# A change to a kernel

A Trainium2 kernel in raw Bass. Each change is traced through the code before it is run; then its result is given, and at the end why.

## The inputs

From the reference program:

~~~python
kernel_name = 'mk_xattn_ffn_d1_seqx_r4_1186a9'
~~~

The reference program's inputs, by name, type and shape:

~~~text
x: float32 [8, 256, 256]
ctx_1024: float32 [8, 77, 256]
mask_BxSxS2_ik1: int32 [8, 256, 77]
L0_xattn_gamma: float32 [256]
L0_xattn_beta: float32 [256]
L0_ffn_w_gate: float32 [256, 8]
L0_ffn_w_gate_up: float32 [8, 256, 2048]
L0_ffn_w_down: float32 [8, 1024, 256]
~~~

## The kernel

This version passes the check below. Parts that the changes do not touch are left out, as marked.

~~~python
from contextlib import ExitStack
import concourse.bass as bass
from concourse import mybir
F32 = mybir.dt.float32
F32R = mybir.dt.float32r
BF16 = mybir.dt.bfloat16
I32 = mybir.dt.int32
ALU = mybir.AluOpType
ACT = mybir.ActivationFunctionType
X = mybir.AxisListType.X
P = 128
NEG = -9e15
# ... lines 13 to 17 left out
def build(nc, x, ctx, mask, gamma, beta, w_gate, w_gate_up, w_down, out):
    B, S, D = x.shape
    T = ctx.shape[1]
    E, _, F2 = w_gate_up.shape
    F = F2 // 2
    KD = D // P
    TOK = B * S
    NT = TOK // P
    TPB = S // P
    HB, HT = B // 2, NT // 2
# ... lines 28 to 34 stand in the diff
    GU = KD * F2 // PIECE
# ... lines 36 to 49 stand in the diff
        def sem(name):
            return stack.enter_context(nc.semaphore(name))
        ident = sb("ident", [P, P])
        before = sb("before", [P, P], BF16)
        ones = sb("ones", [P, P], BF16)
        ones_f = sb("ones_f", [P, P])
        up_to = sb("up_to", [P, E, E])
        descend = sb("descend", [P, E])
        block_start = sb("block_start", [1, NBLK])
# ... lines 59 to 66 stand in the diff
        gamma_c = sb("gamma_c", [P, KD])
        beta_c = sb("beta_c", [P, KD])
        cap = sb("cap", [P, NT, T])
        ctxT = sb("ctxT", [P, B, KD, TE])
        logit = sb("logit", [P, NT, T])
        row_max = sb("row_max", [P, NT])
        row_sum = sb("row_sum", [P, NT])
        rows = sb("rows", [P, NT, DE])
        act = sb("act", [P, 2, HALF])
        gated = sb("gated", [P, 2, HALF])
        y_sb = sb("y_sb", [P, 2, D])
# ... lines 78 to 110 left out
        dinv = sb("dinv", [P, NT])
# ... lines 112 to 118 left out
        last_slot = sb("last_slot", [P, NT])
        both = sb("both", [P, NT])
        lower = sb("lower", [P, NT, E])
        two_sum = sb("two_sum", [P, NT])
# ... lines 123 to 154 stand in the diff
        ps_pT = [bank[i][0:T, 0:TPB * P].rearrange("p (j c) -> p j c", j=TPB) for i in (4, 5)]
        ps_att = [bank[i][:, 0:DE] for i in (6, 7)]
        ps_ctxT = [bank[i][:, 0:2 * KD * T].rearrange("p (b k t) -> p b k t", b=2, k=KD) for i in (2, 3)]
        ps_rank = bank[3][:, 0:NT * E]
        ps_count = bank[4][:, 0:E]
# ... lines 160 to 165 stand in the diff
        ps_tokT = bank[6][:, 0:KD * P]
        ps_y = bank[7]
        def grid(ap):
            return ap.rearrange("p (n e) -> p n e", e=E)
        def over_e(ap):
            return ap.unsqueeze(2).to_broadcast([P, NT, E])
# ... lines 172 to 175 left out
        def at(buf, t):
            return buf[:, bass.ds(t, 1), :].rearrange("p a d -> p (a d)")
        def one(buf, t):
            return buf[:, bass.ds(t, 1)]
# ... lines 180 to 185 left out
        raw_in = sem("raw_in")
        loading = sem("loading")
        const = sem("const")
# ... lines 189 to 195 stand in the diff
        cols_in = sem("cols_in")
        colsum_ps = sem("colsum_ps")
        centred_set = sem("centred_set")
# ... lines 199 to 201 left out
        ctxg_set = sem("ctxg_set")
        sums_ps = sem("sums_ps")
        sums_set = sem("sums_set")
# ... lines 205 to 211 stand in the diff
        ctxT_ps = sem("ctxT_ps")
        ctxT_set = sem("ctxT_set")
        q_set = sem("q_set")
# ... lines 215 to 236 left out
        x1_out = sem("x1_out")
        stats3 = sem("stats3")
        var3 = sem("var3")
        rstd3 = sem("rstd3")
        row_bias_set = sem("row_bias_set")
# ... lines 242 to 259 stand in the diff
        tokT_ps = sem("tokT_ps")
        tokT_hi_set = sem("tokT_hi_set")
        tokT_lo_set = sem("tokT_lo_set")
# ... lines 263 to 265 left out
        aT_ps = sem("aT_ps")
        aT_hi_set = sem("aT_hi_set")
        aT_lo_set = sem("aT_lo_set")
# ... lines 269 to 277 stand in the diff
        def later(b, n):
            return not isinstance(b, int) or b >= n
        def split_high(eng, c):
            eng.wait_ge(raw_in, 16 * (c + 1))
            eng.activation(w2[:, bass.ds(c % (2 * PIECES), 1), :, 0, :].rearrange("p a g d -> p (a g) d"),
                           raw[:, bass.ds(c % RAW, 1)].rearrange("p a g d -> p (a g) d"), ACT.Copy).then_inc(w_hi, 1)
        def split_low(eng, c):
            eng.wait_ge(w_hi, c + 1)
            piece = w2[:, bass.ds(c % (2 * PIECES), 1)]
            eng.tensor_tensor(piece[:, :, :, 1, :].rearrange("p a g d -> p (a g) d"),
                              raw[:, bass.ds(c % RAW, 1)].rearrange("p a g d -> p (a g) d"),
                              piece[:, :, :, 0, :].rearrange("p a g d -> p (a g) d").bitcast(F32),
                              ALU.subtract).then_inc(w_lo, 1)
# ... lines 291 to 302 left out
        def _(sp):
            n = NT // 4
            for i in range(4):
                sp.dma_start(x_sb[:, i * n:(i + 1) * n, 0:D], x_t[:, i * n:(i + 1) * n, :]).then_inc(x_in[i], 16)
                if i == 0:
                    sp.dma_start(ctx_sb[:, :, 0:D], ctx_t).then_inc(ctx_in, 16)
                    sp.dma_start(w_gate_sb[:], w_gate.rearrange("(k p) e -> p k e", p=P)).then_inc(wg_in, 16)
                    for k in range(KD):
                        part = slice(k * P, (k + 1) * P)
                        sp.dma_start(gamma_c[:, k:k + 1], gamma[part].unsqueeze(1)).then_inc(cols_in, 16)
                        sp.dma_start(beta_c[:, k:k + 1], beta[part].unsqueeze(1)).then_inc(cols_in, 16)
                if i == 2:
                    sp.dma_start(cap[:].bitcast(I32), mask_t).then_inc(mask_in, 16)
            sp.dma_start(beta_b[:], beta.partition_broadcast(P)).then_inc(beta_in, 16)
            sp.dma_start(gamma_b[:], gamma.partition_broadcast(P)).then_inc(gamma_in, 16)
            def load_piece(e, i):
                c = PIECES * e + i
                if later(c, 1):
                    sp.wait_ge(raw_in, 16 * c)
                if not isinstance(c, int):
                    sp.sem_inc(loading, 1)
                if later(c, RAW):
                    sp.wait_ge(w_lo, c - RAW + 1)
                if not isinstance(c, int):
                    sp.sem_inc(loading, 1)
                if i < GU:
                    k, half = i // (GU // KD), i % (GU // KD)
# ... lines 330 to 332 left out
                else:
                    f = (i - GU) * HALF
                    sp.dma_start(raw[:, i % RAW],
                                 w_down[bass.ds(e, 1), f:f + HALF, :].rearrange("a (g p) d -> p (a g) d", p=P)
                                 ).then_inc(raw_in, 16)
# ... lines 338 to 345 stand in the diff
            for b in range(B - OWN, B):
                sp.wait_ge(x1_own, b + 1 - (B - OWN))
                sp.dma_start(out_t[:, TPB * b:TPB * (b + 1), :], x_sb[:, TPB * b:TPB * (b + 1), 0:D]).then_inc(x1_out, 16)
            with sp.Fori(1, E) as e:
                for i in range(PIECES):
                    load_piece(e, i)
        @block.gpsimd
        def _(pool):
# ... lines 354 to 364 stand in the diff
                               pattern=[[-1, P]], channel_multiplier=1).then_inc(const, 1)
            pool.affine_select(out=up_to[:], in_=up_to[:], compare_op=ALU.is_ge, fill=0.0, base=0,
                               pattern=[[1, E], [-1, E]], channel_multiplier=0).then_inc(const, 1)
            pool.iota(descend[:], pattern=[[-1, E]], base=E, channel_multiplier=0,
# ... lines 369 to 379 stand in the diff
            pool.wait_ge(cols_in, 32 * KD)
            for i, col in ((1, gamma_c), (2, beta_c)):
                pool.tensor_tensor(wg_sb[:, :, i, :], wg_sb[:, :, 0, :], col[:].unsqueeze(2).to_broadcast([P, KD, E]),
                                   ALU.mult).then_inc(wg_set, 1)
            for i in range(1, 4):
                rsqrt(0, i * NT // 4, (i + 1) * NT // 4, var1, i + 1, rstd1)
            def add_beta(b):
                pool.wait_ge(q_set, b + 1)
                pool.tensor_tensor(two(x_sb, b)[:, :, 0:D], two(x_sb, b)[:, :, 0:D], beta_b[:].unsqueeze(1).to_broadcast([P, TPB, D]),
                                   ALU.add).then_inc(xb_set, 1)
            def times_gamma(b):
                pool.wait_ge(norm2, b + 1)
                a = two(rows, b)[:, :, 0:D]
                pool.tensor_tensor(a, a, gamma_b[:].unsqueeze(1).to_broadcast([P, TPB, D]), ALU.mult).then_inc(gamma_done, 1)
# ... lines 394 to 404 left out
            for b in range(2, B):
                times_gamma(b)
            for b in range(B - OWN, B):
                pool.wait_ge(gamma_done, b + 1)
# ... lines 409 to 451 stand in the diff
            done = {route: 0, tables: 0}
            def after(chain):
                dve.wait_ge(chain, done[chain])
            def step(chain, ins):
                ins.then_inc(chain, 1)
                done[chain] += 1
            def aggregate(n, t0, t1, done, count):
                dve.wait_ge(done, count)
                for t in range(t0, t1):
                    dve.bn_aggr(mv[:, n, t, :], stats[:, n, t, :]).then_inc(done, 1)
                dve.wait_ge(done, count + t1 - t0)
            def x_stats(i):
                n = NT // 4
                dve.wait_ge(x_in[i], 16)
                for t in range(i * n, (i + 1) * n):
                    dve.bn_stats(stats[:, 0, t, :], x_sb[:, t, 0:D]).then_inc(stats1, 1)
                aggregate(0, i * n, (i + 1) * n, stats1, (2 * i + 1) * n)
                dve.tensor_scalar(var_eps[:, 0, i * n:(i + 1) * n], mv[:, 0, i * n:(i + 1) * n, 1], EPS, None,
                                  ALU.add).then_inc(var1, 1)
            def queries(b):
                dve.wait_ge(rstd1, b * 4 // B + 1)
                if b >= 2:
                    dve.wait_ge(qT_ps, b - 1)
                for j in range(TPB):
                    t = TPB * b + j
                    ins = dve.tensor_scalar(q_sb[:, b % 2, j, :], x_sb[:, t, 0:D], mv[:, 0, t, 0:1], rstd[:, 0, t:t + 1],
                                            ALU.subtract, ALU.mult)
                ins.then_inc(q_set, 1)
            def masked_logits(b):
                dve.wait_ge(logit_ps, b + 1)
                tiles = slice(TPB * b, TPB * (b + 1))
                dve.scalar_tensor_tensor(out=logit[:, tiles, :], in0=ps_logit[b % 2][:, :, 0:T], scalar=float(D) ** -0.5,
                                         in1=cap[:, tiles, :], op0=ALU.mult, op1=ALU.min).then_inc(masked, 1)
                dve.tensor_copy(x_logits[:, tiles, :], ps_logit[b % 2][:, :, T:TE]).then_inc(x_gates, 1)
            def shift(h):
                part, top = logit[:, h * HT:(h + 1) * HT, :], row_max[:, h * HT:(h + 1) * HT]
                dve.wait_ge(masked, (h + 1) * HB)
                dve.tensor_reduce(top, part, X, ALU.max).then_inc(max_set, 1)
                dve.wait_ge(max_set, h + 1)
                dve.tensor_tensor(part, part, top.unsqueeze(2).to_broadcast([P, HT, T]), ALU.subtract).then_inc(shifted, 1)
            def divisors(h):
                part = slice(h * HT, (h + 1) * HT)
                dve.wait_ge(probs_set, h + 1)
                dve.tensor_reduce(row_sum[:, part], logit[:, part, :], X, ALU.add).then_inc(sum_set, 1)
# ... lines 496 to 503 left out
            def variances(h):
                aggregate(1, h * HT, (h + 1) * HT, stats2, ready2[h])
                part = slice(h * HT, (h + 1) * HT)
# ... lines 507 to 510 left out
            def scales(h):
                part = slice(h * HT, (h + 1) * HT)
# ... lines 513 to 517 left out
            def residual(b):
                dve.wait_ge(gamma_done, b + 1)
                dve.wait_ge(xb_set, b + 1)
                tiles = slice(TPB * b, TPB * (b + 1))
# ... lines 522 to 529 left out
            def x1_variances(h):
                part = slice(h * HT, (h + 1) * HT)
                aggregate(2, h * HT, (h + 1) * HT, stats3, (HT, 3 * HT)[h])
                dve.tensor_scalar(var_eps[:, 2, part], mv[:, 2, part, 1], EPS, None, ALU.add).then_inc(var3, 1)
            def row_biases(h):
                part = slice(h * HT, (h + 1) * HT)
# ... lines 536 to 636 left out
            dve.tensor_tensor(chosen[:], top1[:], top2[:], ALU.add).then_inc(chosen_set, 1)
# ... lines 638 to 662 left out
            step(route, dve.tensor_tensor(slot_c[:], slot_c[:], chosen[:], ALU.mult))
            dve.wait_ge(rstd3, 2)
            dve.tensor_tensor(gshift[:], gshift[:], over_e(rstd[:, 2, :]), ALU.mult).then_inc(gshift_set, 1)
            row_biases(1)
            after(route)
            step(route, dve.tensor_reduce(last_slot[:], slot_c[:], X, ALU.max))
# ... lines 669 to 676 stand in the diff
            step(tables, dve.tensor_tensor(prob[:], gexp[:], chosen[:], ALU.mult))
            after(tables)
            step(tables, dve.reciprocal(ginv[:], gsum[:]))
            step(tables, dve.tensor_reduce(two_sum[:], prob[:], X, ALU.add))
            step(tables, dve.tensor_tensor(gates[:], prob[:], lower[:], ALU.mult))
            after(tables)
            step(tables, dve.tensor_tensor(denom[:], two_sum[:], ginv[:], ALU.mult))
            step(tables, dve.tensor_reduce(low_prob[:], gates[:], X, ALU.add))
            after(tables)
            step(tables, dve.scalar_tensor_tensor(out=denom_g[:], in0=denom[:], scalar=GATE_EPS, in1=gsum[:],
                                                  op0=ALU.max, op1=ALU.mult))
            step(tables, dve.tensor_tensor(high_prob[:], two_sum[:], low_prob[:], ALU.subtract))
# ... lines 689 to 698 stand in the diff
            after(route)
            step(route, dve.tensor_reduce(expert_f[:], past[:], X, ALU.add))
            step(tables, dve.tensor_tensor(past_start[:], past[:], ends_row, ALU.mult))
            after(route)
            step(route, dve.tensor_copy(expert_i[:], expert_f[:]))
# ... lines 704 to 706 left out
            step(route, dve.tensor_scalar(expert_i[:], expert_i[:], 1, None, ALU.bitwise_and))
            after(tables)
            step(tables, dve.tensor_tensor(due[:, 0, :], block_start[:], began[:], ALU.subtract))
            after(route)
            step(route, dve.tensor_scalar(place_t[:], expert_i[:], float(PIECES), None, ALU.mult))
# ... lines 712 to 748 stand in the diff
                                  ALU.subtract).then_inc(tokT_lo_set, 1)
            def gate_half(b, h):
                dve.wait_ge(gated_set, 2 * b + h + 1)
                if later(b, 1):
                    dve.wait_ge(aT_ps, 2 * b + h - 1)
                dve.tensor_tensor(act[:, h, :], gated[:, h, :], ps_u[h][:, :], ALU.mult).then_inc(act_set, 1)
            def act_low(b, h):
                dve.wait_ge(aT_hi_set, 2 * b + h + 1)
                dve.tensor_tensor(aT_lo[:, h], ps_aT[h][:, :].rearrange("p (k c) -> p k c", k=CH), aT_hi[:, h].bitcast(F32),
                                  ALU.subtract).then_inc(aT_lo_set, 1)
# ... lines 759 to 774 stand in the diff
                act_low(b, 0)
# ... lines 776 to 792 stand in the diff
            with dve.Fori(1, NBLK // 2 - 1) as i:
                experts(2 * i + 1, 1)
                experts(2 * i + 2, 0)
            experts(NBLK - 2, 1)
            experts(NBLK - 1, 0, last=True)
# ... lines 798 to 800 left out
        def _(act_e):
            for g in range(B // 2):
                act_e.wait_ge(ctxT_ps, g + 1)
                act_e.activation(ctxT[:, 2 * g:2 * g + 2, :, 0:T], ps_ctxT[g % 2], ACT.Copy).then_inc(ctxT_set, 1)
            def copy_qT(b):
# ... lines 806 to 808 left out
                act_e.activation(qT[:, b % 2], ps_qT[b % 2], ACT.Copy).then_inc(qT_set, 1)
            def exps(h):
                act_e.wait_ge(shifted, h + 1)
                part = logit[:, h * HT:(h + 1) * HT, :]
                act_e.activation(part, part, ACT.Exp).then_inc(probs_set, 1)
            def copy_pT(b):
                act_e.wait_ge(pT_ps, b + 1)
                act_e.activation(probsT[:, b % 2], ps_pT[b % 2], ACT.Copy).then_inc(pT_set, 1)
            def copy_att(b):
                for j in range(TPB):
                    t = TPB * b + j
                    act_e.wait_ge(att_ps, t + 1)
                    act_e.activation(rows[:, t, :], ps_att[j], ACT.Copy).then_inc(att_set, 1)
            def normed(b):
                act_e.wait_ge(scale2, 2 * (b // HB) + 2)
                for t in range(TPB * b, TPB * (b + 1)):
                    a = rows[:, t, 0:D]
                    ins = act_e.activation(a, a, ACT.Identity, bias=att_bias[:, t:t + 1], scale=att_scale[:, t:t + 1])
                ins.then_inc(norm2, 1)
# ... lines 828 to 830 left out
            act_e.activation(ctx_sb[:, :, D:DE], ps_ctxg, ACT.Copy).then_inc(ctxg_set, 1)
# ... lines 832 to 858 left out
            with act_e.Fori(RAW, PIECES) as c:
                split_high(act_e, c)
            def slot_rows(b):
                for t in range(TPB * b, TPB * (b + 1)):
# ... lines 863 to 898 stand in the diff
            def silu(b, h):
                act_e.wait_ge(gu_ps, 2 * b + h + 1)
                if later(b, 1):
                    act_e.wait_ge(act_set, 2 * b + h - 1)
                act_e.activation(gated[:, h, :], ps_g[h][:, :], ACT.Silu).then_inc(gated_set, 1)
            def act_high(b, h):
                act_e.wait_ge(aT_ps, 2 * b + h + 1)
                if later(b, 1):
                    act_e.wait_ge(down_done, 2 * b + h - 1)
                act_e.activation(aT_hi[:, h], ps_aT[h][:, :].rearrange("p (k c) -> p k c", k=CH), ACT.Copy).then_inc(aT_hi_set, 1)
            def low_result(b):
# ... lines 910 to 958 stand in the diff
                    pe.wait_ge(ctxT_set, g - 1)
                for b in range(2):
                    for k in range(KD):
                        ins = pe.transpose(ps_ctxT[g % 2][:, b, k, :], ctx_sb[:, 2 * g + b, k * P:(k + 1) * P], ident[0:T, 0:T])
                ins.then_inc(ctxT_ps, 1)
            def turn_q(b):
# ... lines 965 to 967 left out
                for j in range(TPB):
                    for k in range(KD):
                        ins = pe.transpose(ps_qT[b % 2][:, KD * j + k, :], q_sb[:, b % 2, j, k * P:(k + 1) * P], ident[:])
                ins.then_inc(qT_ps, 1)
            def logits(b):
# ... lines 973 to 976 left out
                for j in range(TPB):
                    for k in range(KD):
                        ins = pe.matmul(ps_logit[b % 2][:, j, :], qT[:, b % 2, KD * j + k, :], ctxT[:, b, k, :],
                                        start=(k == 0), stop=(k == KD - 1))
                ins.then_inc(logit_ps, 1)
            def turn_probs(b):
                pe.wait_ge(probs_set, b // HB + 1)
                if b >= 2:
                    pe.wait_ge(pT_set, b - 1)
                for j in range(TPB):
                    ins = pe.transpose(ps_pT[b % 2][:, j, :], logit[:, TPB * b + j, :], ident[:])
                ins.then_inc(pT_ps, 1)
# ... lines 989 to 996 left out
            for k in range(KD):
                ins = pe.matmul(ps_colsum, ones_f[:], w_gate_sb[:, k, :], start=(k == 0), stop=(k == KD - 1))
            ins.then_inc(colsum_ps, 1)
            turn_q(0)
            turn_q(1)
            pe.wait_ge(ctxT_set, B // 2)
# ... lines 1003 to 1006 left out
            for b in range(B):
                for k in range(KD):
                    ins = pe.matmul(ps_ctxg[:, b, :], ctxT[:, b, k, 0:T], wg_sb[:, k, 1, :], start=(k == 0), stop=(k == KD - 1))
            ins.then_inc(ctxg_ps, 1)
            for k in range(KD):
                ins = pe.matmul(ps_sums, ones_f[:], wg_sb[:, k, 1:3, :].rearrange("p i e -> p (i e)"),
                                start=(k == 0), stop=(k == KD - 1))
            ins.then_inc(sums_ps, 1)
# ... lines 1015 to 1041 left out
            for t in range(NT):
                pe.matmul(ps_count, ones[:], picks[:, E * t:E * (t + 1)], start=(t == 0), stop=(t == NT - 1))
            pe.matmul(ps_rank, before[:], picks, start=True, stop=False)
# ... lines 1045 to 1050 stand in the diff
                    pe.wait_ge(tokT_lo_set, b)
                for k in range(KD):
                    ins = pe.transpose(ps_tokT[:, k * P:(k + 1) * P], tok[:, s, k * P:(k + 1) * P], ident[:])
                ins.then_inc(tokT_ps, 1)
            def gate_up(b, s, h, place):
# ... lines 1056 to 1059 left out
                for k in range(KD):
                    for tokens, part in ((tokT_hi, 0), (tokT_hi, 1), (tokT_lo, 0)):
                        for half, ps in ((0, ps_g[h]), (1, ps_u[h])):
                            w = w2[:, bass.ds(place + k * (GU // KD) + half, 1), 2 * h:2 * h + 2, part, :]
                            ins = pe.matmul(ps[:, :], tokens[:, s, k, :], w.rearrange("p a g d -> p (a g) d"),
                                            start=(k == 0 and tokens is tokT_hi and part == 0),
                                            stop=(k == KD - 1 and tokens is tokT_lo))
                ins.then_inc(gu_ps, 1)
            def turn_act(b, h):
# ... lines 1069 to 1071 left out
                for c in range(CH):
                    ins = pe.transpose(ps_aT[h][:, c * P:(c + 1) * P], act[:, h, c * P:(c + 1) * P], ident[:])
                ins.then_inc(aT_ps, 1)
            def down(b, h, place):
# ... lines 1076 to 1078 left out
                for c in range(CH):
# ... lines 1080 to 1082 left out
                    ins = pe.matmul(ps_y[:, 0:D], aT_lo[:, h, c, :], w[:, :, 0, :].rearrange("p a d -> p (a d)"),
                                    start=False, stop=(h == 1 and c == CH - 1), skip_group_check=True)
                ins.then_inc(down_done, 1)
            def place_of(b):
                return pe.value_load(place_t[0:1, bass.ds(b, 1)], min_val=0, max_val=PIECES)
            def weights_there(b):
                pe.wait_ge(w_lo, pe.value_load(weights_t[0:1, bass.ds(b, 1)], min_val=PIECES, max_val=PIECES * E))
            def experts(b, s, place_before=None, last=False):
                place = place_of(b)
                weights_there(b)
                gate_up(b, s, 0, place)
                if place_before is None:
                    place_before = place_of(b - 1)
                turn_act(b - 1, 1)
                down(b - 1, 0, place_before)
                if not last:
                    turn_tok(b + 1, 1 - s)
                gate_up(b, s, 1, place)
                turn_act(b, 0)
                down(b - 1, 1, place_before)
                return place
            pe.wait_ge(tables_set, 1)
            turn_tok(0, 0)
            place = place_of(0)
            weights_there(0)
            gate_up(0, 0, 0, place)
# ... lines 1109 to 1114 stand in the diff
                place = experts(2 * i + 1, 1)
                experts(2 * i + 2, 0, place)
            place = experts(NBLK - 2, 1)
            place = experts(NBLK - 1, 0, place, last=True)
            turn_act(NBLK - 1, 1)
# ... lines 1120 to 1123 left out
def kernel(**inputs):
# ... lines 1125 to 1133 left out
    B, S, D = inputs["x"].shape
# ... lines 1135 to 1138 left out
~~~

## The check

Each version is built for the chip and then run in the instruction-level simulator with its race detector on. The run must end, and the outputs must be finite and agree with the reference within bounds. A version can fail by a data race, a semaphore race, a deadlock, NaN or inf, wrong values, a read of memory that it has not written, or a refusal by the build. The simulator fills memory that was never written with NaN and refuses most reads of bytes that still belong to an earlier tile. The race detector takes semaphore waits and drains, with what follows from them, as order. Queue order serves between TensorE's matmuls and transposes, except in the row-tile case below; on another engine it does not order a compute instruction's write after an earlier compute instruction's read, whatever the distance. It also counts as data races, when nothing orders them, two engines on one PSUM bank and 32-partition quadrant, reads included; two matmuls from different row tiles of one tiling mode into one bank and quadrant; and two Pool instructions in which different Q7 cores both read or both write the same 16 partitions, the cores being counted from each operand's start partition. A wait on an engine's compute instruction covers its earlier compute instructions. Most reads of SBUF or PSUM bytes last written under another tensor's name are refused, padding included.

## Change 1, to the kernel above

~~~diff
--- before.py
+++ after.py
@@ -28,7 +28,8 @@
     NBLK = block_count(TOK, E)
     HALF = F // 2
     CH = HALF // P
-    ROW = D + 2
+    NB2 = NBLK + 1
+    SEL = 2 * NT
     DE, TE = D + E, T + E
     PIECE = 4 * D
     PIECES = (KD * F2 + F // P * D) // PIECE
@@ -36,14 +37,13 @@
     RAW = 3
     QUOTA = 2
     OWN = 2
-    GROUPS = 8
     assert NBLK % 2 == 1 and HALF == 512 and TPB == 2 and KD == 2 and F == PIECE and D == 2 * P
     x_t = x.rearrange("b (j p) d -> p (b j) d", p=P)
     mask_t = mask.rearrange("b (j p) t -> p (b j) t", p=P)
     ctx_t = ctx.rearrange("b t d -> t b d")
     out_t = out[0:TOK, :].rearrange("(n p) d -> p n d", p=P)
-    slots = nc.dram_tensor("slots", (NBLK * P, ROW), F32).ap()
-    slots_t = slots.rearrange("(n p) c -> p n c", p=P)
+    rows_d = nc.dram_tensor("rows_d", (TOK + P, D), F32).ap()
+    rows_t = rows_d[0:TOK, :].rearrange("(n p) d -> p n d", p=P)
     with ExitStack() as stack:
         def sb(name, shape, dt=F32):
             return stack.enter_context(nc.sbuf_tensor(name, shape, dt))
@@ -59,8 +59,12 @@
         neg_half = sb("neg_half", [P, NT])
         gamma_b = sb("gamma_b", [P, D])
         beta_b = sb("beta_b", [P, D])
-        empty = sb("empty", [P, ROW])
-        x_sb = sb("x_sb", [P, NT, ROW])
+        empty = sb("empty", [P, D])
+        in_block = sb("in_block", [P, P])
+        block_no = sb("block_no", [P, NB2])
+        token_no = sb("token_no", [P, 2, NT])
+        spare_no = sb("spare_no", [P, 1])
+        x_sb = sb("x_sb", [P, NT, D])
         ctx_sb = sb("ctx_sb", [T, B, DE])
         w_gate_sb = sb("w_gate_sb", [P, KD, E])
         wg_sb = sb("wg_sb", [P, KD, 3, E])
@@ -123,32 +127,42 @@
         low_prob = sb("low_prob", [P, NT])
         high_prob = sb("high_prob", [P, NT])
         idx = sb("idx", [P, 2, NT], I32)
+        slot_in = sb("slot_in", [P, SEL], I32)
+        slot_of = sb("slot_of", [P, SEL], I32)
+        share = sb("share", [P, 2, NT])
+        share_hi = sb("share_hi", [P, SEL], F32R)
+        share_lo = sb("share_lo", [P, SEL], F32R)
+        second = sb("second", [P, NB2])
+        token_f = sb("token_f", [P, NB2])
+        spare_f = sb("spare_f", [P, NB2])
+        row_of = sb("row_of", [P, NB2], I32)
+        share_up = sb("share_up", [P, NB2])
+        share_at = sb("share_at", [P, NB2])
         past = sb("past", [1, NBLK, E - 1])
         past_start = sb("past_start", [1, NBLK, E - 1])
         expert_f = sb("expert_f", [1, NBLK])
         expert_i = sb("expert_i", [1, NBLK], I32)
         began = sb("began", [1, NBLK])
         due = sb("due", [1, 4, NBLK])
-        reached = sb("reached", [1, 2, NT])
-        other = sb("other", [1, 1])
         place_t = sb("place_t", [1, NBLK], I32)
         weights_t = sb("weights_t", [1, NBLK], I32)
-        rows_t = sb("rows_t", [1, NBLK], I32)
-        groups_f = sb("groups_f", [1, 2])
-        groups_t = sb("groups_t", [1, 2], I32)
         split_t = sb("split_t", [1, NBLK + 1], I32)
         raw = sb("raw", [P, RAW, 4, D])
         w2 = sb("w2", [P, 2 * PIECES, 4, 2, D], F32R)
         spent = ctxT[:, :, :, :].rearrange("p b k t -> p (b k t)")
-        tok = spent[:, 0:2 * ROW].rearrange("p (s c) -> p s c", s=2)
-        y_low = spent[:, 2 * ROW:2 * ROW + D]
-        shares = spent[:, 2 * ROW + D:2 * ROW + D + 2 * NT * E].rearrange("p (i n e) -> p i n e", i=2, e=E)
-        keys = logit[:, :, :].rearrange("p n t -> p (n t)")[:, 0:2 * NBLK].rearrange("p (n c) -> p n c", c=2).bitcast(I32)
+        tok = spent[:, 0:2 * D].rearrange("p (s c) -> p s c", s=2)
+        y_low = spent[:, 2 * D:3 * D]
+        shares = spent[:, 3 * D:3 * D + 2 * NT * E].rearrange("p (i n e) -> p i n e", i=2, e=E)
+        def piece_rows(c, n):
+            return w2[:, c:c + n].rearrange("p a b g d -> p (a b g d)")
+        place_sel = piece_rows(PIECES, 2).rearrange("p (i c) -> p i c", i=SEL)
+        block_sel, token_at, up_at, low_at = (piece_rows(PIECES + 2 + i, 1)[:, 0:SEL * NB2].rearrange("p (i n) -> p i n", i=SEL)
+                                              for i in range(4))
+        assert 2 * PIECES >= PIECES + 6 and SEL * P == 2 * 2 * PIECE and SEL * NB2 <= 2 * PIECE
         tokT_hi = sb("tokT_hi", [P, 2, KD, P], F32R)
         tokT_lo = sb("tokT_lo", [P, 2, KD, P], F32R)
         aT_hi = sb("aT_hi", [P, 2, CH, P], F32R)
         aT_lo = sb("aT_lo", [P, 2, CH, P], F32R)
-        y_idx = sb("y_idx", [P, 2], I32)
         bank = [stack.enter_context(nc.psum_tensor(f"bank{i}", [P, 512], F32)) for i in range(8)]
         ps_qT = [bank[i][:, :].rearrange("p (j c) -> p j c", j=TPB * KD) for i in (0, 1)]
         ps_logit = [bank[i][:, 0:TPB * TE].rearrange("p (j t) -> p j t", j=TPB) for i in (2, 3)]
@@ -160,6 +174,8 @@
         ps_ctxg = bank[4][0:T, 0:B * E].rearrange("p (b e) -> p b e", e=E)
         ps_sums = bank[5][:, 0:2 * E]
         ps_colsum = bank[7][:, 0:E]
+        ps_token = bank[4][:, 0:NB2]
+        ps_share = bank[7][:, 0:2 * NB2].rearrange("p (i n) -> p i n", i=2)
         ps_g = [bank[0], bank[2]]
         ps_u = [bank[1], bank[3]]
         ps_aT = [bank[4], bank[5]]
@@ -189,7 +205,8 @@
         zeroed = sem("zeroed")
         empty_set = sem("empty_set")
         spare_out = sem("spare_out")
-        slots_empty = sem("slots_empty")
+        rows_spare = sem("rows_spare")
+        rows_out = sem("rows_out")
         stats1 = sem("stats1")
         var1 = sem("var1")
         rstd1 = sem("rstd1")
@@ -205,7 +222,6 @@
         x_gates = sem("x_gates")
         x_part = sem("x_part")
         att_part = sem("att_part")
-        ids_set = sem("ids_set")
         cap_step = sem("cap_step")
         cap_set = sem("cap_set")
         xb_set = sem("xb_set")
@@ -242,18 +258,25 @@
         rows_set = sem("rows_set")
         route = sem("route")
         tables = sem("tables")
-        first_index = sem("first_index")
-        last_index = sem("last_index")
-        weights_set = sem("weights_set")
-        rows_again = sem("rows_again")
+        index_set = sem("index_set")
+        split_index = sem("split_index")
+        block_sel_set = sem("block_sel_set")
+        place_sel_set = sem("place_sel_set")
+        token_at_set = sem("token_at_set")
+        token_ps = sem("token_ps")
+        row_step = sem("row_step")
+        row_of_set = sem("row_of_set")
+        share_step = sem("share_step")
+        share_set = sem("share_set")
+        share_at_set = sem("share_at_set")
+        share_ps = sem("share_ps")
+        share_up_set = sem("share_up_set")
+        share_there = sem("share_there")
         gshift_set = sem("gshift_set")
         gexp_set = sem("gexp_set")
         chosen_set = sem("chosen_set")
         rank_ps = sem("rank_ps")
-        first_sent = [sem(f"first_sent{i}") for i in range(GROUPS)]
-        last_sent = sem("last_sent")
         tables_set = sem("tables_set")
-        rows_seen = sem("rows_seen")
         w_hi = sem("w_hi")
         w_lo = sem("w_lo")
         tok_in = [sem(f"tok_in{i}") for i in range(2)]
@@ -269,9 +292,6 @@
         down_done = sem("down_done")
         y_low_set = sem("y_low_set")
         y_set = sem("y_set")
-        idx_set = sem("idx_set")
-        keys_set = sem("keys_set")
-        adding = sem("adding")
         added = sem("added")
         def arrival(b, s):
             return 8 * (b - s) + 16
@@ -338,8 +358,8 @@
             for i in range(PIECES):
                 load_piece(0, i)
             sp.wait_ge(empty_set, 1)
-            sp.dma_start(slots_t, empty[:].unsqueeze(1).to_broadcast([P, NBLK, ROW])).then_inc(slots_empty, 16)
-            sp.dma_start(out[TOK:TOK + P, :], empty[:, 0:D]).then_inc(spare_out, 16)
+            sp.dma_start(rows_d[TOK:TOK + P, :], empty[:]).then_inc(rows_spare, 16)
+            sp.dma_start(out[TOK:TOK + P, :], empty[:]).then_inc(spare_out, 16)
             with sp.Fori(0, B - OWN) as b:
                 sp.wait_ge(x1_set, b + 1)
                 sp.dma_start(out_t[:, bass.ds(TPB * b, TPB), :], two(x_sb, b)[:, :, 0:D]).then_inc(x1_out, 16)
@@ -354,11 +374,11 @@
             pool.memset(ident[:], 0.0).then_inc(zeroed, 1)
             pool.memset(before[:], 0.0).then_inc(zeroed, 1)
             pool.memset(up_to[:], 1.0).then_inc(zeroed, 1)
-            pool.memset(empty[:], 0.0).then_inc(zeroed, 1)
+            pool.memset(empty[:], 0.0).then_inc(empty_set, 1)
             pool.memset(neg_half[:], -0.5).then_inc(const, 1)
             pool.memset(ones[:], 1.0).then_inc(const, 1)
             pool.memset(ones_f[:], 1.0).then_inc(const, 1)
-            pool.wait_ge(zeroed, 4)
+            pool.wait_ge(zeroed, 3)
             pool.affine_select(out=ident[:], in_=ident[:], compare_op=ALU.not_equal, fill=1.0, base=0,
                                pattern=[[-1, P]], channel_multiplier=1).then_inc(const, 1)
             pool.affine_select(out=before[:], in_=before[:], compare_op=ALU.is_ge, fill=1.0, base=0,
@@ -369,11 +389,18 @@
                       allow_small_or_imprecise_dtypes=True).then_inc(const, 1)
             pool.iota(block_start[:], pattern=[[P, NBLK]], base=0, channel_multiplier=0,
                       allow_small_or_imprecise_dtypes=True).then_inc(const, 1)
-            pool.iota(empty[:, D + 1:D + 2].bitcast(I32), pattern=[[0, 1]], base=TOK, channel_multiplier=1).then_inc(empty_set, 1)
+            pool.iota(in_block[:], pattern=[[1, P]], base=0, channel_multiplier=0,
+                      allow_small_or_imprecise_dtypes=True).then_inc(const, 1)
+            pool.iota(block_no[:], pattern=[[1, NB2]], base=0, channel_multiplier=0,
+                      allow_small_or_imprecise_dtypes=True).then_inc(const, 1)
+            pool.iota(token_no[:], pattern=[[TOK, 2], [P, NT]], base=1, channel_multiplier=1,
+                      allow_small_or_imprecise_dtypes=True).then_inc(const, 1)
+            pool.iota(spare_no[:], pattern=[[0, 1]], base=TOK + 1, channel_multiplier=1,
+                      allow_small_or_imprecise_dtypes=True).then_inc(const, 1)
             def rsqrt(n, t0, t1, ready, count, done):
                 pool.wait_ge(ready, count)
                 pool.tensor_tensor(rstd[:, n, t0:t1], var_eps[:, n, t0:t1], neg_half[:, 0:t1 - t0], ALU.pow).then_inc(done, 1)
-            pool.wait_ge(const, 8)
+            pool.wait_ge(const, 12)
             rsqrt(0, 0, NT // 4, var1, 1, rstd1)
             pool.wait_ge(centred_set, 1)
             pool.tensor_copy(ctxT[:, :, :, T:TE], wg_sb[:, :, 0, :].unsqueeze(1).to_broadcast([P, B, KD, E])).then_inc(ctxw_set, 1)
@@ -409,43 +436,43 @@
                 pool.tensor_tensor(two(x_sb, b)[:, :, 0:D], two(rows, b)[:, :, 0:D], two(x_sb, b)[:, :, 0:D],
                                    ALU.add).then_inc(x1_own, 1)
             rsqrt(2, 0, HT, var3, 1, rstd3)
-            pool.wait_ge(att_part, 1)
-            for buf in (rows, x_sb):
-                pool.iota(buf[:, :, D + 1:D + 2].bitcast(I32), pattern=[[P, NT], [0, 1]], base=0,
-                          channel_multiplier=1).then_inc(ids_set, 1)
+            for i in range(RAW, PIECES - 1):
+                split_low(pool, i)
             rsqrt(2, HT, NT, var3, 2, rstd3)
-            def send(buf, half, n, done):
+            split_low(pool, PIECES - 1)
+            def at_block(out_sel, value):
+                pool.tensor_tensor(out_sel, block_sel.bitcast(F32), value.unsqueeze(2).to_broadcast([P, SEL, NB2]),
+                                   ALU.mult).then_inc(token_at_set if out_sel is token_at else share_at_set, 1)
+            pool.wait_ge(block_sel_set, 1)
+            at_block(token_at, token_no[:].rearrange("p i n -> p (i n)"))
+            def gather(b):
+                if b >= 2:
+                    pool.wait_ge(tokT_ps, b - 1)
                 pool.indirect_dma_start(
-                    out=slots, out_offset=bass.IndirectOffsetOnAxis(ap=idx[:, half, n:n + 1], axis=0),
-                    in_=buf[:, n, 0:ROW], in_offset=None).then_inc(done, 16)
-            pool.wait_ge(slots_empty, 16)
-            pool.wait_ge(ids_set, 2)
-            pool.wait_ge(first_index, 1)
-            pool.wait_ge(weights_set, 1)
-            for n in range(NT):
-                if n % TPB == 0:
-                    pool.wait_ge(rows_set, n // TPB + 1)
-                send(rows, 0, n, first_sent[n * GROUPS // NT])
-            pool.wait_ge(last_index, 1)
-            pool.wait_ge(weights_set, 2)
-            for n in range(NT):
-                if n % TPB == 0:
-                    pool.wait_ge(rows_again, n // TPB + 1)
-                send(x_sb, 1, n, last_sent)
+                    out=tok[:, b % 2, :], out_offset=None,
+                    in_=rows_d, in_offset=bass.IndirectOffsetOnAxis(ap=row_of[:, b:b + 1], axis=0)).then_inc(tok_in[b % 2], 16)
+            pool.wait_ge(rows_spare, 16)
+            pool.wait_ge(rows_out, 16 * B)
+            pool.wait_ge(row_of_set, 1)
+            gather(0)
+            gather(1)
+            pool.wait_ge(share_set, 2)
+            at_block(up_at, share_hi[:].bitcast(F32))
+            at_block(low_at, share_lo[:].bitcast(F32))
             pool.wait_ge(x1_out, 16 * B)
             pool.wait_ge(spare_out, 16)
-            def add(b, s):
+            def add(b):
                 pool.wait_ge(y_set, b + 1)
-                pool.wait_ge(idx_set, b + 1)
-                pool.sem_inc(adding, 1)
+                if b > 0:
+                    pool.wait_ge(added, 16 * b)
                 pool.indirect_dma_start(
-                    out=out, out_offset=bass.IndirectOffsetOnAxis(ap=y_idx[:, s:s + 1], axis=0),
-                    in_=y_sb[:, s, :], in_offset=None, compute_op=ALU.add).then_inc(added, 16)
-                pool.wait_ge(added, 16 * (b + 1))
-            add(0, 0)
-            with pool.Fori(0, NBLK // 2) as i:
-                add(2 * i + 1, 1)
-                add(2 * i + 2, 0)
+                    out=out, out_offset=bass.IndirectOffsetOnAxis(ap=row_of[:, b:b + 1], axis=0),
+                    in_=y_sb[:, b % 2, :], in_offset=None, compute_op=ALU.add).then_inc(added, 16)
+            for b in range(NBLK):
+                if b + 2 < NBLK:
+                    gather(b + 2)
+                add(b)
+            pool.wait_ge(added, 16 * NBLK)
         @block.vector
         def _(dve):
             ready2 = (HT, 3 * HT)
@@ -669,8 +696,20 @@
             step(route, dve.tensor_reduce(both[:], slot_c[:], X, ALU.add))
             after(route)
             dve.scalar_tensor_tensor(out=idx[:, 0, :], in0=both[:], scalar=-1.0, in1=last_slot[:],
-                                     op0=ALU.add, op1=ALU.subtract).then_inc(first_index, 1)
-            dve.tensor_scalar(idx[:, 1, :], last_slot[:], -1.0, None, ALU.add).then_inc(last_index, 1)
+                                     op0=ALU.add, op1=ALU.subtract).then_inc(index_set, 1)
+            dve.tensor_scalar(idx[:, 1, :], last_slot[:], -1.0, None, ALU.add).then_inc(index_set, 1)
+            slots = idx[:].rearrange("p i n -> p (i n)")
+            dve.wait_ge(index_set, 2)
+            dve.tensor_scalar(slot_of[:], slots, P.bit_length() - 1, None, ALU.arith_shift_right).then_inc(split_index, 1)
+            dve.tensor_scalar(slot_in[:], slots, P - 1, None, ALU.bitwise_and).then_inc(split_index, 1)
+            dve.wait_ge(split_index, 1)
+            dve.tensor_tensor(block_sel, block_no[:].unsqueeze(1).to_broadcast([P, SEL, NB2]),
+                              slot_of[:].unsqueeze(2).to_broadcast([P, SEL, NB2]), ALU.is_equal).then_inc(block_sel_set, 1)
+            dve.wait_ge(split_index, 2)
+            for i in range(2):
+                part = slice(i * NT, (i + 1) * NT)
+                dve.tensor_tensor(place_sel[:, part, :], in_block[:].unsqueeze(1).to_broadcast([P, NT, P]),
+                                  slot_in[:, part].unsqueeze(2).to_broadcast([P, NT, P]), ALU.is_equal).then_inc(place_sel_set, 1)
             dve.wait_ge(gexp_set, 1)
             after(tables)
             step(tables, dve.tensor_reduce(gsum[:], gexp[:], X, ALU.add))
@@ -689,10 +728,21 @@
             after(tables)
             step(tables, dve.reciprocal(dinv[:], denom_g[:]))
             after(tables)
-            dve.wait_ge(ids_set, 1)
-            dve.tensor_tensor(rows[:, :, D], low_prob[:], dinv[:], ALU.mult).then_inc(weights_set, 1)
-            dve.wait_ge(ids_set, 2)
-            dve.tensor_tensor(x_sb[:, :, D], high_prob[:], dinv[:], ALU.mult).then_inc(weights_set, 1)
+            dve.tensor_tensor(share[:, 0, :], low_prob[:], dinv[:], ALU.mult).then_inc(share_step, 1)
+            dve.tensor_tensor(share[:, 1, :], high_prob[:], dinv[:], ALU.mult).then_inc(share_step, 1)
+            dve.wait_ge(token_ps, 1)
+            dve.tensor_scalar(second[:], ps_token, TOK + 0.5, -float(TOK), ALU.is_gt, ALU.mult).then_inc(row_step, 1)
+            dve.tensor_scalar(spare_f[:], ps_token, 0.0, spare_no[:], ALU.is_equal, ALU.mult).then_inc(row_step, 1)
+            dve.wait_ge(row_step, 1)
+            dve.scalar_tensor_tensor(out=token_f[:], in0=ps_token, scalar=-1.0, in1=second[:],
+                                     op0=ALU.add, op1=ALU.add).then_inc(row_step, 1)
+            dve.wait_ge(row_step, 3)
+            dve.tensor_tensor(row_of[:], token_f[:], spare_f[:], ALU.add).then_inc(row_of_set, 1)
+            shares_f = share[:].rearrange("p i n -> p (i n)")
+            dve.wait_ge(share_step, 2)
+            dve.tensor_copy(share_hi[:], shares_f).then_inc(share_set, 1)
+            dve.wait_ge(share_set, 1)
+            dve.tensor_tensor(share_lo[:], shares_f, share_hi[:].bitcast(F32), ALU.subtract).then_inc(share_set, 1)
             ends_row = ends[0:1, 0:E - 1].unsqueeze(1).to_broadcast([1, NBLK, E - 1])
             start_row = block_start[:].unsqueeze(2).to_broadcast([1, NBLK, E - 1])
             step(route, dve.tensor_tensor(past[:], start_row, ends_row, ALU.is_ge))
@@ -712,37 +762,25 @@
             after(tables)
             step(tables, dve.tensor_scalar(due[:, 0, :], due[:, 0, :], QUOTA / P, float(QUOTA + PIECES), ALU.mult, ALU.add))
             step(route, dve.tensor_scalar(weights_t[:], expert_f[:], float(PIECES), float(PIECES), ALU.mult, ALU.add))
-            step(route, dve.tensor_scalar(rows_t[:], expert_f[:], 1.0, 16.0 * NT, ALU.min, ALU.mult))
             step(route, dve.tensor_scalar(due[:, 1, :], expert_f[:], float(PIECES), None, ALU.mult))
-            for b in range(2):
-                step(route, dve.tensor_scalar(reached[:, b, :], grid(ps_rank)[0:1, :, 0], float(P * (b + 1)), None, ALU.is_lt))
-            step(route, dve.tensor_scalar(other[:], expert_f[:, 1:2], 1.0, float(GROUPS), ALU.min, ALU.mult))
             after(route)
             after(tables)
             step(tables, dve.tensor_tensor(due[:, 0, :], due[:, 0, :], due[:, 1, :], ALU.add))
             step(route, dve.tensor_scalar(due[:, 2, :], due[:, 1, :], 2.0 * PIECES, float(PIECES * E), ALU.add, ALU.min))
             step(route, dve.tensor_scalar(due[:, 3, :], due[:, 1, :], float(PIECES), None, ALU.add))
-            step(route, dve.tensor_reduce(groups_f[:], reached[:].rearrange("p b (g n) -> p b g n", g=GROUPS)[:, :, :, 0], X, ALU.add))
             after(route)
             after(tables)
             step(tables, dve.tensor_tensor(due[:, 0, 0:NBLK - 1], due[:, 0, 0:NBLK - 1], due[:, 3, 1:NBLK], ALU.max))
-            step(route, dve.tensor_copy(groups_t[:, 0:1], groups_f[:, 0:1]))
-            step(route, dve.tensor_tensor(groups_t[:, 1:2], groups_f[:, 1:2], other[:], ALU.max))
             after(tables)
             step(tables, dve.tensor_tensor(split_t[:, 1:NBLK + 1], due[:, 0, :], due[:, 2, :], ALU.min))
             after(tables)
             after(route)
             dve.memset(split_t[:, 0:1], PIECES).then_inc(tables_set, 1)
-            with dve.Fori(RAW, PIECES) as c:
-                split_low(dve, c)
-            def copy_rows(b):
-                tiles = slice(TPB * b, TPB * (b + 1))
-                dve.wait_ge(x1_out, 16 * B)
-                dve.wait_ge(rows_set, b + 1)
-                dve.tensor_copy(x_sb[:, tiles, 0:D], rows[:, tiles, 0:D]).then_inc(rows_again, 1)
-            def take_keys(b, s):
-                dve.wait_ge(tok_in[s], arrival(b, s))
-                dve.tensor_copy(at(keys, b), tok[:, s, D:D + 2].bitcast(I32)).then_inc(keys_set, 1)
+            def shares_there():
+                dve.wait_ge(share_ps, 1)
+                dve.tensor_copy(share_up[:], ps_share[:, 0, :]).then_inc(share_up_set, 1)
+                dve.wait_ge(share_up_set, 1)
+                dve.tensor_tensor(share_at[:], ps_share[:, 1, :], share_up[:], ALU.add).then_inc(share_there, 1)
             def tok_low(b, s):
                 dve.wait_ge(tokT_hi_set, b + 1)
                 dve.tensor_tensor(tokT_lo[:, s], ps_tokT.rearrange("p (k c) -> p k c", k=KD), tokT_hi[:, s].bitcast(F32),
@@ -759,16 +797,13 @@
             def weighted(b, s):
                 if later(b, 2):
                     dve.wait_ge(added, 16 * (b - 1))
-                dve.wait_ge(keys_set, b + 1)
-                dve.tensor_copy(y_idx[:, s:s + 1], at(keys, b)[:, 1:2]).then_inc(idx_set, 1)
                 dve.wait_ge(y_low_set, b + 1)
-                dve.scalar_tensor_tensor(out=y_sb[:, s, :], in0=ps_y[:, 0:D], scalar=at(keys, b)[:, 0:1].bitcast(F32),
+                dve.scalar_tensor_tensor(out=y_sb[:, s, :], in0=ps_y[:, 0:D], scalar=one(share_at, b),
                                          in1=y_low, op0=ALU.mult, op1=ALU.add).then_inc(y_set, 1)
             def experts(b, s, last=False):
                 gate_half(b, 0)
                 act_low(b - 1, 1)
                 if not last:
-                    take_keys(b + 1, 1 - s)
                     tok_low(b + 1, 1 - s)
                     pieces = pieces_due(dve, b)
                 gate_half(b, 1)
@@ -776,17 +811,12 @@
                 weighted(b - 1, 1 - s)
                 if not last:
                     split_due(dve, pieces, split_low)
-            for b in range(HB):
-                copy_rows(b)
-            take_keys(0, 0)
             tok_low(0, 0)
-            for b in range(HB, B):
-                copy_rows(b)
             gate_half(0, 0)
-            take_keys(1, 1)
             tok_low(1, 1)
             gate_half(0, 1)
             act_low(0, 0)
+            shares_there()
             split_due(dve, pieces_due(dve, 0), split_low)
             experts(1, 1)
             experts(2, 0)
@@ -863,36 +893,23 @@
                     ins = act_e.activation(rows[:, t, 0:D], x_sb[:, t, 0:D], ACT.Identity, bias=row_bias[:, t:t + 1],
                                            scale=rstd[:, 2, t:t + 1])
                 ins.then_inc(rows_set, 1)
+            def write_rows(b):
+                act_e.wait_ge(rows_set, b + 1)
+                act_e.dma_start(rows_t[:, TPB * b:TPB * (b + 1), :], rows[:, TPB * b:TPB * (b + 1), 0:D]).then_inc(rows_out, 16)
             act_e.wait_ge(row_bias_set, 1)
             for b in range(HB):
                 slot_rows(b)
+                if b > 0:
+                    write_rows(b - 1)
             act_e.wait_ge(gshift_set, 1)
             act_e.activation(gexp[:], gshift[:], ACT.Exp).then_inc(gexp_set, 1)
             act_e.wait_ge(row_bias_set, 2)
             for b in range(HB, B):
                 slot_rows(b)
+                write_rows(b - 1)
+            write_rows(B - 1)
             act_e.activation(inv_sq[:, 0:1], inv_sq[:, 0:1], ACT.Silu)
             act_e.wait_ge(tables_set, 1)
-            def early_block_sent(b):
-                act_e.wait_ge(first_sent[0], 16 * NT // GROUPS)
-                groups = act_e.value_load(groups_t[0:1, b:b + 1], min_val=1, max_val=GROUPS)
-                for g in range(1, GROUPS):
-                    with act_e.If(groups > g):
-                        act_e.wait_ge(first_sent[g], 16 * NT // GROUPS)
-            def all_first_sent():
-                for g in range(GROUPS):
-                    act_e.wait_ge(first_sent[g], 16 * NT // GROUPS)
-            def wait_unless_zero(of, count):
-                with act_e.If(count > 0):
-                    act_e.wait_ge(of, count)
-                    act_e.sem_inc(rows_seen, 1)
-            def load_rows(b, s):
-                all_sent = act_e.value_load(rows_t[0:1, bass.ds(b, 1)], min_val=0, max_val=16 * NT)
-                wait_unless_zero(last_sent, all_sent)
-                if later(b, 2):
-                    act_e.wait_ge(tokT_ps, b - 1)
-                    act_e.wait_ge(keys_set, b - 1)
-                act_e.dma_start(tok[:, s, :], at(slots_t, b)).then_inc(tok_in[s], 16)
             def tok_high(b, s):
                 act_e.wait_ge(tokT_ps, b + 1)
                 act_e.activation(tokT_hi[:, s], ps_tokT.rearrange("p (k c) -> p k c", k=KD), ACT.Copy).then_inc(tokT_hi_set, 1)
@@ -910,49 +927,37 @@
                 act_e.wait_ge(down_done, 2 * b + 2)
                 if later(b, 1):
                     act_e.wait_ge(y_set, b)
-                act_e.activation(y_low, ps_y[:, D:2 * D], ACT.Copy, scale=at(keys, b)[:, 0:1].bitcast(F32)).then_inc(y_low_set, 1)
-            def experts(b, s, loads=1, late=False, last=False):
+                act_e.activation(y_low, ps_y[:, D:2 * D], ACT.Copy, scale=one(share_at, b)).then_inc(y_low_set, 1)
+            def experts(b, s, last=False):
                 silu(b, 0)
                 act_high(b - 1, 1)
                 if not last:
-                    if loads > 1:
-                        load_rows(b + 2, s)
                     tok_high(b + 1, 1 - s)
-                    if loads > 0:
-                        load_rows(b + 3, 1 - s)
                     pieces = pieces_due(act_e, b)
                 silu(b, 1)
                 act_high(b, 0)
                 low_result(b - 1)
-                if late:
-                    load_rows(b + 2, s)
                 if not last:
                     split_due(act_e, pieces, split_high)
-            early_block_sent(0)
-            load_rows(0, 0)
             tok_high(0, 0)
-            early_block_sent(1)
-            load_rows(1, 1)
             silu(0, 0)
             tok_high(1, 1)
             silu(0, 1)
             act_high(0, 0)
-            all_first_sent()
-            load_rows(2, 0)
             split_due(act_e, pieces_due(act_e, 0), split_high)
-            experts(1, 1, loads=0, late=True)
-            experts(2, 0, loads=2)
-            with act_e.Fori(1, NBLK // 2 - 2) as i:
+            act_e.wait_ge(share_there, 1)
+            experts(1, 1)
+            experts(2, 0)
+            with act_e.Fori(1, NBLK // 2 - 1) as i:
                 experts(2 * i + 1, 1)
                 experts(2 * i + 2, 0)
-            experts(NBLK - 4, 1)
-            for b in range(NBLK - 3, NBLK):
-                experts(b, b % 2, loads=0, last=b == NBLK - 1)
+            experts(NBLK - 2, 1)
+            experts(NBLK - 1, 0, last=True)
             act_high(NBLK - 1, 1)
             low_result(NBLK - 1)
         @block.tensor
         def _(pe):
-            pe.wait_ge(const, 8)
+            pe.wait_ge(const, 12)
             pe.wait_ge(ctx_in, 16)
             for g in range(B // 2):
                 if g >= 2:
@@ -1045,6 +1050,19 @@
             for d in range(1, NT):
                 ins = pe.matmul(ps_rank[:, E * d:], ones[:], picks[:, 0:E * (NT - d)], start=False, stop=(d == NT - 1))
             ins.then_inc(rank_ps, 1)
+            pe.wait_ge(token_at_set, 1)
+            for i in range(SEL):
+                if i % NT == 0:
+                    pe.wait_ge(place_sel_set, i // NT + 1)
+                ins = pe.matmul(ps_token, place_sel[:, i, :], token_at[:, i, :], start=(i == 0), stop=(i == SEL - 1))
+            ins.then_inc(token_ps, 1)
+            def turn_shares():
+                pe.wait_ge(share_at_set, 2)
+                both_at = w2[:, PIECES + 4:PIECES + 6].rearrange("p a b g d -> p a (b g d)")
+                for i in range(SEL):
+                    ins = pe.matmul(ps_share, place_sel[:, i, :], both_at[:, :, i * NB2:(i + 1) * NB2],
+                                    start=(i == 0), stop=(i == SEL - 1))
+                ins.then_inc(share_ps, 1)
             def turn_tok(b, s):
                 pe.wait_ge(tok_in[s], arrival(b, s))
                 if later(b, 1):
@@ -1109,6 +1127,8 @@
             gate_up(0, 0, 1, place)
             turn_tok(1, 1)
             turn_act(0, 0)
+            turn_shares()
+            pe.wait_ge(share_there, 1)
             place = experts(1, 1)
             experts(2, 0, place)
             with pe.Fori(1, NBLK // 2 - 1) as i:
~~~

### Trace

1. Hunks in order.
- Constants and DRAM: `ROW`, `GROUPS` and `slots` go. `NB2 = NBLK + 1`, `SEL = 2 * NT`, `rows_d (TOK + P, D)` and `rows_t` come.
- SBUF: `empty` and `x_sb` narrow to D. New are `in_block`, `block_no`, `token_no`, `spare_no`, `slot_in`, `slot_of`, `share*`, `second`, `token_f`, `spare_f`, `row_of`, `share_up` and `share_at`. `keys` and `y_idx` go. `tok`, `y_low` and `shares` are repacked in `ctxT`.
- Scratch in `w2`: `place_sel`, `block_sel`, `token_at`, `up_at`, `low_at`.
- PSUM: `ps_token` in bank 4, `ps_share` in bank 7.
- Semaphores: slot, key and id ones go; `index_set` to `share_there`, `rows_spare` and `rows_out` come.
- SP: `rows_d` spare rows and `out` spare rows are zeroed.
- Pool: iotas, `const` 12, `split_low` for 3..5, `at_block`, gathers, unrolled adds.
- Vector: selectors, token decode, share split, `shares_there`; `copy_rows` and `take_keys` go.
- Scalar: `write_rows`; `load_rows` goes; a `share_there` wait is added.
- Tensor: token matmuls, `turn_shares`, a `share_there` wait.

2. Sizes. D = 256, F = 1024, KD = 2, PIECE = 1024, so PIECES = (2*2048 + 8*256)/1024 = 6 and `w2` has 12 pieces. The assert `SEL * P == 2 * 2 * PIECE` gives SEL = 32, NT = 16, B = 8, TOK = 2048. One piece is 4*2*256 = 2048 words. `place_sel` is pieces 6 and 7 (4096 words = 32*128). `block_sel`, `token_at`, `up_at` and `low_at` are pieces 8, 9, 10 and 11. These are exactly the slots of expert 1's pieces c = 6..11, since `split_high` writes slot `c % (2 * PIECES)`.

3. Constants. Pool increments: three memsets (`neg_half`, `ones`, `ones_f`), two selects on `ident` and `before`, `up_to`, `descend`, `block_start` make 8; four new iotas make 12. Both waits on `const` say 12. `zeroed` has three memsets left and the wait says 3. `empty_set` now comes from the memset itself, and SP waits for it. These counts agree.

4. Are the selector writes ordered on Vector? `idx` halves increment `index_set` to 2, then the wait is 2. `split_index` 1 covers `slot_of`, 2 covers `slot_in`. `place_sel` writes halves 0 and 1 with `place_sel_set`; the tensor queue waits 1 at i = 0 and 2 at i = 16. `token_at` is made by Pool after `block_sel_set`, and PE waits `token_at_set`. Each read has a writer and a wait.

5. Decoding: an assigned first-half slot gives token+1, a second-half one gives 2048+token+1. Above 2048.5, `second` is -2048; `token_f` subtracts 1 and adds `second`. An empty slot sums to 0, so `token_f` = -1 and `spare_f` = 2049+p, giving 2048+p, a spare row inside `rows_d`. `row_step` reaches 3 before `row_of`. The arithmetic closes.

6. Banks. `ps_token` in bank 4 is read by Vector before `gate_half(0, 0)` on the same engine. PE's first `turn_act(0, 0)` into bank 4 needs that activation, so the read is earlier. The wait inside `turn_act` stands in left-out lines. `ps_share` in bank 7 is read in `shares_there`, and PE waits `share_there` before `experts(1, 1)`, where `down(0, ...)` first writes bank 7. That one closes with `pe.wait_ge(share_there, 1)`.

7. Gathers. `gather(2)` waits `tokT_ps` 1, so block 0's `tok[0]` has been transposed. `tok_in[0]` goes 16, 32 and `arrival(2, 0)` = 32; `arrival(3, 1)` = 32 on `tok_in[1]`. Gathers in flight together use different semaphores. Rows are written by `write_rows`, 8 DMAs, and Pool waits 128 on `rows_out` plus `rows_spare`. The adds wait `added` 16*b, so two accumulating DMAs never overlap. No cycle shows: gather(2) needs only `turn_tok(0)`.

8. Pool now does `split_low(3..5)`. SP's load of c = 6 waits `w_lo` ≥ 6 - 3 + 1 = 4. Who splits pieces 0..2 is left out, so whether `w_lo` has mixed setters there cannot be settled. For Vector's later piece 6, PE's `weights_there(0)` requires 6 before any activation, so that increment follows Pool's six.

9. How long must the scratch live? `turn_shares` comes after `turn_act(0, 0)` on PE. It reads `place_sel[:, i, :]` (pieces 6, 7) and `both_at` = `w2[:, 10:12]`, for i = 0..31, and increments `share_ps` at the end. Who writes pieces 6 and 7 next? Scalar does: `act_high(0, 0)`, then `split_due(act_e, pieces_due(act_e, 0), split_high)`, and only afterwards `act_e.wait_ge(share_there, 1)`.

10. How many pieces are due at block 0? `split_t[0]` is 6. `due[0,0]` = 0*QUOTA/P + 8 + 0 = 8, raised to at least 6*expert(1)+6, then capped at min(12, 6E). So `split_t[1]` is 8 when block 1 is still expert 0, and 12 when it is expert 1. Scalar therefore splits at least c = 6 and c = 7 here, both `place_sel`. The bodies of `pieces_due` and `split_due` are left out, but their table and names give this range.

11. Does something in `split_high(6)` hold it until the matmuls end? Its wait is `eng.wait_ge(raw_in, 16 * (c + 1))` = 112. SP's load of c = 6 waits `raw_in` 96 and `w_lo` 4, both met long before. `act_high(0, 0)` waits `aT_ps` 1, incremented by the last transpose of `turn_act(0, 0)`, which precedes `turn_shares` on PE. A wait on that instruction covers earlier PE work, not later. So Scalar may write `w2[:, 6, :, 0, :]` as soon as the transposes finish, while PE reads `place_sel` for 32 matmuls. PE in addition may have to wait for `share_at_set` 2.

12. Does Vector's order help? `shares_there()` precedes Vector's own `split_due`, so `split_low` is safe. But `split_low` waits for `w_hi`, it does not delay `split_high`. The unchanged left-out helpers cannot name `share_there` or `share_ps`, which are new. A wait for `down_done` in them would not fit either: `down(0, ...)` runs after `pe.wait_ge(share_there, 1)` and may itself follow a `weights_there(1)` that needs these pieces. The write by Scalar and the reads by PE on pieces 6 and 7 stay unordered.

13. Weighing. Operands look legal: one PSUM input per Vector instruction, Pool only on SBUF, F32R pairs in the matmuls. The firm fault is a write-after-read race in SBUF: `split_high(6)` and `split_high(7)` against `turn_shares`. It needs no special data, since `split_t[1]` is at least 8. Corrupted shares would come after it. The possible `w_lo` question at pieces 0..2 ranks below. The forecast is that the race detector reports a data race.

Verdict before the run: it fails with a data race (chance of passing: 6 in 100).

### Result

The version failed with a data race.

~~~text
RaceCondition: Single-core race (core 0)
WRITE(w2) without proper synchronization with prior op READ(w2) which is PE instruction #229, but this WRITE is only synchronized with PE instructions through #228.
Prior Instruction I-2681 :  PE Matmult wait:S[share_at_set]>=2 out=[dt.float32@bank7_set:[[512, 128], [1, 80]]] in=[dt.float32r@w2_set+20480:[[24576, 128], [2048, 2], [1, 40]], dt.float32r@w2_set+12288:[[24576, 128], [1, 128]]] start_tensor_calc=True stop_tensor_calc=False tile_size=(128, 128) tile_position=(0, 0) 
Current Instruction I-1819 : ACT Activation out=[dt.float32r@w2_set:R[Activation_tmp_1817][[24576, 128], [512, 4], [1, 256]]] in=[dt.float32@raw_set:R[Activation_tmp_1809][[3072, 128], [1, 1024]], 0, 1, 0] func=ActivationFunctionType.Copy  update:S[w_hi]++1
Prior Instruction Traceback:
  File 
~~~

## Trying a fix

Steps 9 to 11 found this: READ PE #229 is the `turn_shares` matmul on `w2_set+12288`, piece 6; WRITE I-1819 is the `split_high` activation, ordered only through #228. The traceback is cut. Scalar needs its `share_there` wait before `split_due`; later users then follow it.

~~~diff
--- before.py
+++ after.py
@@ -945,6 +945,6 @@
             silu(0, 1)
             act_high(0, 0)
+            act_e.wait_ge(share_there, 1)
             split_due(act_e, pieces_due(act_e, 0), split_high)
-            act_e.wait_ge(share_there, 1)
             experts(1, 1)
             experts(2, 0)
~~~

`share_there` follows `share_ps`, hence all reads of `place_sel` and `both_at`, and through `share_at_set` also the Pool reads. No cycle shows: `turn_shares` and `shares_there` need only block 0's six pieces and `act_high(0, 0)`, which stays ahead of the wait. No count changes. The remaining risk is a hidden second fault, chiefly the mixed setters of `w_lo` at pieces 0 to 2, whose split is in left-out lines. Chance of passing: 79 in 100.

The patched version passed the check.

The pass confirms that the moved wait cures the fault and leaves no other report; the patched version was not run on a chip. It gives up the overlap of Scalar's first `split_due` with `turn_shares`. The forecast's "need only block 0's six pieces and `act_high(0, 0)`" is too narrow: both gathers, `share_at_set` 2 and both `silu` calls of block 0 are needed too. All of these stand free of the moved wait.

## Why change 1 failed

The rule comes from the check's statement and the code: Scalar may overwrite bytes that PE still reads only after a wait that follows the last read. Before the change, pieces 6 to 11 held no scratch, so their first writer had no earlier reader to wait for.

A chip could be harmed too (not run). The Trainium skill's architecture overview states that engines run in parallel and that unsynchronised access to the same memory is a real hazard. Overwritten selectors would give wrong shares.

The trace in hindsight. The forecast of a data race was right. Steps 9 to 11 decided it, and they hold.

Steps 10 and 12 rested on the left-out bodies of `pieces_due` and `split_due`; the message settles that nothing in them orders the write after the matmul. Step 7's "gather(2) needs only `turn_tok(0)`" is too narrow: in Pool's program `gather(2)` also stands behind the waits on `share_set`, `x1_out` and `spare_out`. Step 8's "Pool's six" is right: Pool splits pieces 0 to 2 in left-out lines and pieces 3 to 5 in the diff, so it makes all of the first six increments of `w_lo`. Step 8 left the splitting of pieces 0 to 2 open. The patched version has those lines unchanged and no semaphore race was reported there, so it shows no such fault under the checker. Step 6 left the wait inside `turn_act` unseen; the pass likewise reports no fault on bank 4.

To carry over. When scratch is placed in a buffer that a pipeline will refill, find the first refill on each engine that writes it, and check that a wait which covers the last scratch read, directly or through what another engine has waited for, stands before that refill in that engine's own program.
